# A change to a kernel

A Trainium2 kernel in Tile for eight cores. Each change is traced through the code before it is run; then its result is given, and at the end why.

## The inputs

From the reference program:

~~~python
kernel_name = 'mk_flamingo_gated_d1_seqx_r4_f8da83'
~~~

The reference program's inputs, by name, type and shape, before any split over the cores:

~~~text
x: bfloat16 [64, 128, 256]
ctx_1024: bfloat16 [64, 128, 256]
g_xattn: bfloat16 [1]
g_ffn: bfloat16 [1]
L0_ffn_w_router: bfloat16 [256, 16]
L0_ffn_b_router: bfloat16 [16]
L0_ffn_w1: bfloat16 [1024, 256]
L0_ffn_b1: bfloat16 [1024]
L0_ffn_w2: bfloat16 [256, 1024]
L0_ffn_b2: bfloat16 [256]
~~~

## The kernel

This version passes the check below.

~~~python
import numpy as np
from concourse import bass, mybir
from concourse.libnrt import get_dma_mask_from_physical, logical_to_physical_core_id, PhysicalAddress
BF = mybir.dt.bfloat16
F32 = mybir.dt.float32
ALU = mybir.AluOpType
AF = mybir.ActivationFunctionType
ENG = mybir.EngineType
NB, S, D, H, NH, NE = 8, 128, 256, 1024, 16, 16
NC = 8
BIG = -1.0e30
def input_shard_spec():
    sh = (("core_a", "core_b", "hbm"), None, None)
    return {"x": sh, "ctx_1024": sh}
def _consts(nc):
    import ml_dtypes
    ident = np.eye(128, dtype=np.float32)
    p = np.arange(128)
    par = np.stack([(p // 16) % 2 == 0, (p // 16) % 2 == 1], axis=1).astype(np.float32)
    ind = np.zeros((16, H), np.float32)
    for e in range(NE):
        ind[e, 64 * e:64 * (e + 1)] = 1.0
    return (
        nc.inline_tensor(ident.astype(ml_dtypes.bfloat16), "ident_c"),
        nc.inline_tensor(par, "par_c"),
        nc.inline_tensor(ind.astype(ml_dtypes.bfloat16), "ind_c"),
    )
def kernel(tc, ins, outs):
    nc = tc.nc
    out = outs[0]
    x_d, c_d = ins["x"], ins["ctx_1024"]
    ident_d, par_d, ind_d = _consts(nc)
    with (
        tc.sbuf_pool(name="const", bufs=1) as cp,
        tc.sbuf_pool(name="work", bufs=3) as wp,
        tc.sbuf_pool(name="pt", bufs=3) as ptp,
        tc.psum_pool(name="ps", bufs=2) as sp,
        tc.psum_pool(name="pm", bufs=1) as mp,
    ):
        ident = cp.tile([128, 128], BF, name="ident")
        par = cp.tile([128, 2], F32, name="par")
        ind = cp.tile([128, H], BF, name="ind")
        mks = [cp.tile([128, 128], BF, name=f"mk{i}") for i in range(3)]
        xt = [cp.tile([128, 2, D], BF, name=f"x{i}") for i in range(4)]
        vt = [cp.tile([128, 2, D + 16], BF, name=f"v{i}") for i in range(4)]
        w1n = cp.tile([128, 8, D], BF, name="w1n")
        w2n = cp.tile([128, 2, H], BF, name="w2n")
        wr = cp.tile([128, 2, NE], BF, name="wr")
        br = cp.tile([128, NE], BF, name="br")
        b2 = cp.tile([128, D], BF, name="b2")
        g = cp.tile([128, 2], BF, name="g")
        xv = x_d[:, :, :].rearrange("b s d -> s b d")
        cv = c_d[:, :, :].rearrange("b s d -> s b d")
        w1v = ins["L0_ffn_w1"][:, :].rearrange("(c p) d -> p c d", p=128)
        nc.scalar.dma_start(out=w1n[:, 0:4, :], in_=w1v[:, 0:4, :])
        nc.scalar.preload_act_table_set("natural_log_exp_and_others")
        nc.sync.dma_start(out=xt[0][:, 0, :], in_=xv[:, 0, :])
        nc.sync.dma_start(out=ident[:], in_=ident_d[:, :])
        nc.sync.dma_start(out=vt[0][:, 0, 0:D], in_=cv[:, 0, :])
        nc.sync.dma_start(out=xt[0][:, 1, :], in_=xv[:, 1, :])
        nc.sync.dma_start(out=par[:], in_=par_d[:, :])
        nc.sync.dma_start(out=w1n[:, 4:8, :], in_=w1v[:, 4:8, :])
        nc.sync.dma_start(out=vt[0][:, 1, 0:D], in_=cv[:, 1, :])
        nc.sync.dma_start(out=xt[1][:], in_=xv[:, 2:4, :])
        nc.sync.dma_start(out=w2n[:], in_=ins["L0_ffn_w2"][:, :].rearrange("(c p) h -> p c h", p=128))
        nc.gpsimd.memset(ind[:], 0.0)
        for i in range(4):
            nc.gpsimd.memset(vt[i][:, :, D:D + 16], 1.0)
        nc.gpsimd.dma_start(out=g[:, 0:1], in_=ins["g_xattn"][:].unsqueeze(0).to_broadcast([128, 1]))
        nc.gpsimd.dma_start(out=g[:, 1:2], in_=ins["g_ffn"][:].unsqueeze(0).to_broadcast([128, 1]))
        nc.gpsimd.dma_start(out=wr[:], in_=ins["L0_ffn_w_router"][:, :].rearrange("(c p) e -> p c e", p=128))
        nc.gpsimd.dma_start(out=b2[:], in_=ins["L0_ffn_b2"][:].unsqueeze(0).to_broadcast([128, D]))
        nc.sync.dma_start(out=vt[1][:, :, 0:D], in_=cv[:, 2:4, :])
        nc.sync.dma_start(out=xt[2][:], in_=xv[:, 4:6, :])
        nc.sync.dma_start(out=ind[1:17, :], in_=ind_d[:, :])
        nc.sync.dma_start(out=ind[0:1, :], in_=ins["L0_ffn_b1"][:].unsqueeze(0))
        nc.sync.dma_start(out=br[:], in_=ins["L0_ffn_b_router"][:].unsqueeze(0).to_broadcast([128, NE]))
        nc.sync.dma_start(out=vt[2][:, :, 0:D], in_=cv[:, 4:6, :])
        nc.sync.dma_start(out=xt[3][:], in_=xv[:, 6:8, :])
        nc.sync.dma_start(out=vt[3][:, :, 0:D], in_=cv[:, 6:8, :])
        tg = cp.tile([128, 2], F32, name="tg")
        eps = cp.tile([128, 1], F32, name="eps")
        ones = cp.tile([128, 128], BF, name="ones")
        wrf = cp.tile([128, 2, NE], F32, name="wrf")
        wrh = cp.tile([128, 2, 2, NE], BF, name="wrh")
        w1T = cp.tile([128, 2, H], BF, name="w1T")
        w2T = cp.tile([128, 8, D], BF, name="w2T")
        recv = cp.tile([128, NC, NB, D], BF, name="recv")
        yo = [cp.tile([128, D], BF, name=f"yo{b}") for b in range(NB)]
        mv1 = [cp.tile([128, 2, 2], F32, name=f"mv1_{i}") for i in range(4)]
        nm1 = [cp.tile([128, 2], F32, name=f"nm1_{i}") for i in range(4)]
        rs1 = [cp.tile([128, 2], F32, name=f"rs1_{i}") for i in range(4)]
        xh = [cp.tile([128, D], BF, name=f"xh{b}") for b in range(NB)]
        bank = {"o": "a", "tx": "a", "lp": "a", "mT": "c", "hp0": "b", "tq": "b", "hp1": "c", "y": "d"}
        def mtile(name, tag=None):
            return mp.tile([128, 512], F32, name=name, tag=tag or bank[name])
        def mtile_bf(name, tag=None):
            return mp.tile([128, 1024], BF, name=name, tag=tag or bank[name])
        def X(b):
            return xt[b // 2][:, b % 2, :]
        def V(b):
            return vt[b // 2][:, b % 2, :]
        st = {}
        def ln1_stats_v(i, js=(0, 1)):
            for j in js:
                s6 = wp.tile([128, 6], F32, name="s6")
                nc.vector.bn_stats(s6[:], xt[i][:, j, :])
                nc.vector.bn_aggr(mv1[i][:, j, :], s6[:])
            w = slice(js[0], js[-1] + 1)
            nc.vector.tensor_scalar(nm1[i][:, w], mv1[i][:, w, 0], -1.0, None, ALU.mult)
        def ln1_stats_a(i, js=(0, 1)):
            w = slice(js[0], js[-1] + 1)
            nc.scalar.activation(rs1[i][:, w], mv1[i][:, w, 1], AF.Ln, bias=eps[:])
            nc.scalar.activation(rs1[i][:, w], rs1[i][:, w], AF.Exp, scale=-0.5)
        def ln1_stats(i, js=(0, 1)):
            ln1_stats_v(i, js)
            ln1_stats_a(i, js)
        def mvn(v):
            if ("mvn", v) not in st:
                st["mvn", v] = wp.tile([128, 2, 2], F32, name="mvn")
            return st["mvn", v]
        def ln1_next(b):
            s6 = wp.tile([128, 6], F32, name="s6")
            nc.vector.bn_stats(s6[:], X(b))
            yield
            mv = mvn(b - 4)
            nc.vector.bn_aggr(mv[:, 1, :], s6[:])
            yield
            nm = wp.tile([128, 1], F32, name="nmn")
            nc.vector.tensor_scalar(nm[:], mv[:, 1, 0:1], -1.0, None, ALU.mult)
            st["nm", b] = nm
            yield
        def ln1_apply(b, eng):
            i, j = b // 2, b % 2
            if b >= 4:
                eng.tensor_scalar(xh[b][:], X(b), st.pop(("nm", b))[:], st.pop(("rs", b))[:], ALU.add, ALU.mult)
                return
            eng.tensor_scalar(xh[b][:], X(b), nm1[i][:, j:j + 1], rs1[i][:, j:j + 1], ALU.add, ALU.mult)
        def T_pe(b):
            p = mtile_bf("tq")
            for c in range(2):
                nc.tensor.transpose(p[:, 128 * c:128 * c + 128], xh[b][:, 128 * c:128 * c + 128], ident[:])
            for c in range(2):
                nc.tensor.transpose(p[:, 256 + 128 * c:384 + 128 * c], V(b)[:, 128 * c:128 * c + 128], ident[:])
            st["tq", b] = p
        def T_ev(b):
            p = st.pop(("tq", b))
            kT = wp.tile([128, 2, 128], BF, name="kT")
            qT = wp.tile([128, 2, 2, 128], BF, name="qT")
            pq = p[:, 0:256].rearrange("p (c q) -> p c q", c=2)
            nc.vector.tensor_scalar(qT[:, :, 0, :], pq, par[:, 0:1], None, ALU.mult)
            yield
            nc.vector.tensor_scalar(qT[:, :, 1, :], pq, par[:, 1:2], None, ALU.mult)
            yield
            nc.vector.tensor_copy(kT[:], p[:, 256:512].rearrange("p (c q) -> p c q", c=2))
            st["qk", b] = (qT, kT)
            yield
        def S_pe(b):
            qT, kT = st.pop(("qk", b))
            ss = [sp.tile([128, 8, 128], F32, name="s") for _ in range(2)]
            for c in range(2):
                for t in range(2):
                    for g2 in range(2):
                        r = 32 * (2 * t + g2)
                        nc.tensor.matmul(
                            ss[t][:, 4 * g2 + 2 * c:4 * g2 + 2 * c + 2, :],
                            lhsT=kT[r:r + 32, c, :], rhs=qT[r:r + 32, c, :, :],
                            start=True, stop=True, tile_position=(r, 0))
            for t in range(2):
                st["s", b, t] = ss[t]
        def S_exp(b, t):
            P = ptp.tile([128, 8, 128], BF, name=f"P{t}")
            nc.scalar.activation(P[:], st.pop(("s", b, t))[:], AF.Exp, scale=0.25)
            st["P", b, t] = P
        def S_mask(b, t):
            P = st["P", b, t]
            nc.gpsimd.affine_select(out=P[:], in_=P[:], pattern=[[0, 8], [1, 128]], compare_op=ALU.is_ge,
                                    fill=0.0, base=0, channel_multiplier=-1)
        def PV_pe(b, t):
            if t == 0:
                st["o", b] = mtile("o")
            o = st["o", b]
            P = st.pop(("P", b, t))
            for i in range(8):
                g2, c, eo = (i >> 2) & 1, (i >> 1) & 1, i & 1
                h = 8 * c + 2 * (2 * t + g2) + eo
                rhs = V(b)[:, 16 * h:D + 16].rearrange("p (n d) -> p n d", d=16)[:, ::(16 - h), :]
                nc.tensor.matmul(o[:, 32 * h:32 * h + 32], lhsT=P[:, i, :], rhs=rhs, start=True, stop=True)
        def PV_ev(b):
            o = st.pop(("o", b))
            ov = o[:].rearrange("p (h n d) -> p h n d", h=16, n=2)
            a = wp.tile([128, D], BF, name="a")
            rd = wp.tile([128, 16, 1], F32, name="rd")
            nc.vector.reciprocal(rd[:], ov[:, :, 1, 0:1])
            yield
            nc.vector.scalar_tensor_tensor(a[:].rearrange("p (h d) -> p h d", h=16), ov[:, :, 0, :], tg[:, 0:1],
                                           rd[:].to_broadcast([128, 16, 16]), ALU.mult, ALU.mult)
            yield
            x1 = wp.tile([128, D], BF, name="x1")
            nc.vector.tensor_tensor(x1[:], a[:], X(b), ALU.add)
            st["x1", b] = [x1]
            yield
            s6 = wp.tile([128, 6], F32, name="s6f")
            mv = mvn(b)
            nc.vector.bn_stats(s6[:], x1[:])
            yield
            nc.vector.bn_aggr(mv[:, 0, :], s6[:])
            st["x1", b] += [mv]
            yield
            x1b = wp.tile([128, D], BF, name="x1b")
            nc.vector.tensor_tensor(x1b[:], x1[:], b2[:], ALU.add)
            st["x1b", b] = x1b
            yield
        def PV_rs(b):
            mv = st["x1", b][1]
            n = 2 if b + 4 < NB else 1
            lnv = wp.tile([128, 2], F32, name="lnv")
            rr = wp.tile([128, 2], F32, name="rr")
            r2g = wp.tile([128, 1], F32, name="r2g")
            mk = mks[b % 3]
            nc.scalar.activation(lnv[:, 0:n], mv[:, 0:n, 1], AF.Ln, bias=eps[:])
            nc.scalar.activation(rr[:, 0:n], lnv[:, 0:n], AF.Exp, scale=-0.5)
            r2 = rr[:, 0:1]
            if n == 2:
                st["rs", b + 4] = rr[:, 1:2]
            st["x1", b] += [r2, mk, r2g]
            yield
            nc.scalar.activation(mk[:, 0:1], lnv[:, 0:1], AF.Exp, scale=0.5)
            nc.scalar.activation(mk[:, 32:33], mv[:, 0, 0:1], AF.Copy)
            nc.scalar.activation(r2g[:], rr[:, 0:1], AF.Copy, scale=tg[:, 1:2])
            yield
        def X_pe(b):
            x1 = st["x1", b][0]
            p = mtile_bf("tx")
            for c in range(2):
                nc.tensor.transpose(p[:, 128 * c:128 * c + 128], x1[:, 128 * c:128 * c + 128], ident[:])
            st["tx", b] = p
        def X_ev(b):
            xT = wp.tile([128, 2, 128], BF, name="xT")
            nc.vector.tensor_copy(xT[:], st.pop(("tx", b))[:, 0:256].rearrange("p (c q) -> p c q", c=2))
            st["xT", b] = xT
        def R_pe(b):
            xT = st["xT", b]
            lp = mtile("lp")
            for c in range(2):
                for l in range(2):
                    nc.tensor.matmul(lp[:, 0:16], lhsT=xT[:, c, :], rhs=wrh[:, l, c, :], start=(c + l == 0),
                                     stop=(c + l == 2))
            st["lp", b] = lp
        def R_ev(b):
            _, _, r2, mk, _ = st["x1", b]
            lg = wp.tile([128, 16], F32, name="lg")
            nc.vector.scalar_tensor_tensor(lg[:], st.pop(("lp", b))[:, 0:16], r2, br[:], ALU.mult, ALU.add)
            yield
            m8 = wp.tile([128, 8], F32, name="m8")
            nc.vector.max(m8[:], lg[:])
            yield
            nc.vector.tensor_scalar(mk[:, 1:17], lg[:], m8[:, 3:4], BIG, ALU.is_lt, ALU.mult)
            yield
        def M_pe(b):
            p = mtile_bf("mT")
            nc.tensor.transpose(p[:, 0:128], st["x1", b][3][:], ident[:])
            st["mT", b] = p
        def M_ev(b):
            mT = wp.tile([128, 128], BF, name="mTs")
            nc.vector.tensor_copy(mT[:], st.pop(("mT", b))[:, 0:128])
            st["mTs", b] = mT
        def F1_pe(b, half, jjs=(0, 1, 2, 3)):
            xT, mT = st["xT", b], st["mTs", b]
            if jjs[0] == 0:
                st["hp", b, half] = mtile(f"hp{half}")
            hp = st["hp", b, half]
            for jj in jjs:
                j = 4 * half + jj
                for c in range(2):
                    nc.tensor.matmul(hp[:, 128 * jj:128 * jj + 128], lhsT=w1T[:, c, 128 * j:128 * j + 128],
                                     rhs=xT[:, c, :], start=(c == 0), stop=False)
                nc.tensor.matmul(hp[:, 128 * jj:128 * jj + 128], lhsT=ind[:, 128 * j:128 * j + 128], rhs=mT[:],
                                 start=False, stop=True)
        def F1_ev(b, half):
            hT = wp.tile([128, 4, 128], BF, name=f"hT{half}")
            nc.scalar.activation(hT[:], st.pop(("hp", b, half))[:].rearrange("p (j q) -> p j q", j=4), AF.Relu)
            st["hT", b, half] = hT
        def F2_pe(b, half):
            if half == 0:
                st["y", b] = mtile("y")
            hT = st.pop(("hT", b, half))
            for jj in range(4):
                j = 4 * half + jj
                nc.tensor.matmul(st["y", b][:, 0:256], lhsT=hT[:, jj, :], rhs=w2T[:, j, :], start=(j == 0), stop=(j == 7))
        def F2_ev(b):
            _, _, _, _, r2g = st.pop(("x1", b))
            nc.vector.scalar_tensor_tensor(yo[b][:], st.pop(("y", b))[:, 0:256], r2g[:], st.pop(("x1b", b))[:], ALU.mult, ALU.add)
        def W1(k):
            p = mtile_bf("tw", "cd"[k])
            for c in range(2):
                for j in range(4):
                    nc.tensor.transpose(p[:, 512 * c + 128 * j:512 * c + 128 * j + 128],
                                        w1n[:, 4 * k + j, 128 * c:128 * c + 128], ident[:])
            yield
            nc.vector.tensor_copy(w1T[:, :, 512 * k:512 * k + 512], p[:].rearrange("p (c h) -> p c h", c=2))
            yield
        def W2(j2):
            p = mtile_bf("tw", "c")
            for jj in range(4):
                j = 4 * j2 + jj
                for c in range(2):
                    nc.tensor.transpose(p[:, 256 * jj + 128 * c:256 * jj + 128 * c + 128],
                                        w2n[:, c, 128 * j:128 * j + 128], ident[:])
            yield
            dst, src = w2T[:, 4 * j2:4 * j2 + 4, :], p[:].rearrange("p (j d) -> p j d", j=4)
            if j2 == 0:
                nc.scalar.copy(dst, src)
            else:
                nc.vector.tensor_copy(dst, src)
            yield
        def WS(k):
            p = mtile("ws", "d")
            for c in range(2):
                nc.tensor.matmul(p[:], lhsT=ones[:], rhs=w1T[:, c, 512 * k:512 * k + 512], start=(c == 0),
                                 stop=(c == 1))
            yield
            nc.scalar.activation(ind[32:33, 512 * k:512 * k + 512], p[32:33, :], AF.Copy, scale=-256.0)
            yield
        def WR():
            p = mtile("wc", "b")
            for c in range(2):
                nc.tensor.matmul(p[:, 0:16], lhsT=ones[:], rhs=wr[:, c, :], start=(c == 0), stop=(c == 1))
            yield
            for c in range(2):
                nc.vector.tensor_tensor(wrf[:, c, :], wr[:, c, :], p[:, 0:16], ALU.subtract)
            nc.vector.tensor_copy(wrh[:, 0, :, :], wrf[:])
            nc.vector.tensor_tensor(wrh[:, 1, :, :], wrf[:], wrh[:, 0, :, :], ALU.subtract)
            yield
        def gates():
            nc.vector.tensor_scalar(tg[:], tg[:], 1.0, None, ALU.add)
            nc.vector.reciprocal(tg[:], tg[:])
            nc.vector.tensor_scalar(tg[:], tg[:], -2.0, 1.0, ALU.mult, ALU.add)
        ovw = out[:, :, :].rearrange("(r b) s d -> s r b d", r=NC)
        phys = [logical_to_physical_core_id(n) for n in range(128)]
        def send(b):
            for arm in tc.SwitchCoreId([ENG.Pool, ENG.SP], n=128):
                r = arm.logical % 8
                root = phys[arm.logical - r]
                if r:
                    pa = PhysicalAddress.from_phys(root)
                    cc.remote_dma(recv[:, r, b, :], yo[b][:], remote_sem=cc.sems[b], pid=pa.pnc,
                                  routing_id=pa.rid, dma_engine_mask=get_dma_mask_from_physical(int(arm), root))
                else:
                    if b == 0:
                        cc.wait_entry_barrier(synchronizes=[])
                    nc.sync.dma_start(out=ovw[:, 0, b, :], in_=yo[b][:])
                    inc = sum(bin(get_dma_mask_from_physical(phys[arm.logical + q], root)).count("1")
                              for q in range(1, 8))
                    cc.wait_inc(cc.sems[b], inc, acquire=[recv[:, 1:8, b, :]])
                    nc.sync.dma_start(out=ovw[:, 1:8, b, :], in_=recv[:, 1:8, b, :])
        with tc.collective(replica_groups=[list(range(8))], shared_outs=[recv[:]], sems=NB) as cc:
            with tc.manual_schedule(engines={ENG.PE, ENG.Activation, ENG.DVE, ENG.Pool}):
                nc.vector.memset(eps[:], 1e-5)
                for m in mks:
                    nc.gpsimd.memset(m[:], 0.0)
                nc.vector.memset(ones[:], 1.0 / 256)
                def go(g, n=9):
                    for _ in range(n):
                        if next(g, 1):
                            break
                w10, w11, w20, w21, ws0, ws1, wc = W1(0), W1(1), W2(0), W2(1), WS(0), WS(1), WR()
                w10, w11, w20, w21, ws0, ws1, wc = W1(0), W1(1), W2(0), W2(1), WS(0), WS(1), WR()
                ln1_stats(0, (0,))
                ln1_apply(0, nc.vector)
                ln1_stats(0, (1,))
                T_pe(0)
                go(w10, 1)
                go(T_ev(0))
                ln1_apply(1, nc.vector)
                go(w10, 1)
                S_pe(0)
                S_exp(0, 0)
                S_mask(0, 0)
                nc.scalar.activation(tg[:], g[:], AF.Exp, scale=2.0)
                S_exp(0, 1)
                S_mask(0, 1)
                T_pe(1)
                go(w11, 1)
                go(T_ev(1))
                gates()
                go(w11, 1)
                S_pe(1)
                S_exp(1, 0)
                go(wc, 1)
                ln1_stats(1)
                ln1_apply(2, nc.gpsimd)
                S_mask(1, 0)
                S_exp(1, 1)
                ln1_apply(3, nc.gpsimd)
                S_mask(1, 1)
                go(wc, 1)
                go(ws0)
                PV_pe(0, 0)
                PV_pe(0, 1)
                go(w20)
                T_pe(2)
                pv = PV_ev(0)
                te = T_ev(2)
                ln = ln1_next(4)
                go(pv, 1)
                go(ln, 1)
                go(pv, 1)
                go(ln, 1)
                go(pv, 1)
                go(ln, 1)
                X_pe(0)
                go(te, 1)
                go(pv, 1)
                go(te, 1)
                go(pv, 1)
                X_ev(0)
                go(te, 1)
                rs = PV_rs(0)
                go(rs, 1)
                S_pe(2)
                R_pe(0)
                re = R_ev(0)
                S_exp(2, 0)
                S_mask(2, 0)
                go(ln1_next(5))
                T_pe(3)
                te = T_ev(3)
                go(re, 1)
                go(te, 1)
                go(re, 1)
                go(te, 1)
                go(re, 1)
                go(te, 1)
                go(rs, 1)
                go(ws1, 1)
                go(w21, 1)
                go(ws1, 1)
                S_exp(2, 1)
                nc.vector.tensor_scalar(b2[:], b2[:], tg[:, 1:2], None, ALU.mult)
                go(w21, 1)
                M_pe(0)
                M_ev(0)
                go(ln1_next(6))
                go(pv)
                for v in range(1, NB + 1):
                    hv, hs, ht = v < NB, v + 2 < NB, v + 3 < NB
                    pv = te = re = rs = iter(())
                    if hv:
                        PV_pe(v, 0)
                        PV_pe(v, 1)
                        pv = PV_ev(v)
                    go(pv, 3)
                    F1_pe(v - 1, 0)
                    F1_ev(v - 1, 0)
                    if v + 3 < NB:
                        ln1_apply(v + 3, nc.gpsimd)
                    if v + 1 < NB:
                        S_mask(v + 1, 1)
                    if v >= 3:
                        send(v - 3)
                    if hs:
                        S_pe(v + 2)
                    F1_pe(v - 1, 1, (0, 1))
                    if not hs:
                        F1_pe(v - 1, 1, (2, 3))
                    if hv:
                        X_pe(v)
                        go(pv, 2)
                        if v == 1:
                            go(ln1_next(7))
                        X_ev(v)
                        rs = PV_rs(v)
                        go(rs, 1)
                    if hs:
                        F1_pe(v - 1, 1, (2, 3))
                    else:
                        F2_pe(v - 1, 0)
                    F1_ev(v - 1, 1)
                    go(rs, 1)
                    if hs:
                        S_exp(v + 2, 0)
                        S_mask(v + 2, 0)
                        S_exp(v + 2, 1)
                    if ht:
                        T_pe(v + 3)
                        te = T_ev(v + 3)
                    if hv:
                        R_pe(v)
                        re = R_ev(v)
                    go(te, 1)
                    go(re, 1)
                    go(te, 1)
                    go(re, 1)
                    go(te, 1)
                    go(re, 1)
                    go(pv)
                    if hs:
                        F2_pe(v - 1, 0)
                    F2_pe(v - 1, 1)
                    if hv:
                        M_pe(v)
                        M_ev(v)
                    F2_ev(v - 1)
                send(NB - 2)
                send(NB - 1)
~~~

## The check

Each version is built for the chip and then run in the instruction-level simulator with its race detector on. The run must end, and the outputs must be finite and agree with the reference within bounds. A version can fail by a data race, a semaphore race, a deadlock, NaN or inf, wrong values, a read of memory that it has not written, or a refusal by the build. The simulator fills memory that was never written with NaN and refuses most reads of bytes that still belong to an earlier tile. Tile gives a tile its slot at its first write; tiles of one tag take their slots in the order in which the code first writes them, while other ready work may be reordered; a deadlock over slots is found when the kernel is built.

## Change 1, to the kernel above

~~~diff
--- before.py
+++ after.py
@@ -9,6 +9,7 @@
 NB, S, D, H, NH, NE = 8, 128, 256, 1024, 16, 16
 NC = 8
 BIG = -1.0e30
+LIM = 300.0
 def input_shard_spec():
     sh = (("core_a", "core_b", "hbm"), None, None)
     return {"x": sh, "ctx_1024": sh}
@@ -213,7 +214,7 @@
             yield
         def PV_rs(b):
             mv = st["x1", b][1]
-            n = 2 if b + 4 < NB else 1
+            n = 2 if b + 4 < NB and ("nm", b + 4) in st else 1
             lnv = wp.tile([128, 2], F32, name="lnv")
             rr = wp.tile([128, 2], F32, name="rr")
             r2g = wp.tile([128, 1], F32, name="r2g")
@@ -288,9 +289,10 @@
             for jj in range(4):
                 j = 4 * half + jj
                 nc.tensor.matmul(st["y", b][:, 0:256], lhsT=hT[:, jj, :], rhs=w2T[:, j, :], start=(j == 0), stop=(j == 7))
-        def F2_ev(b):
+        def F2_ev(b, dst=None):
+            dst = yo[b][:] if dst is None else dst
             _, _, _, _, r2g = st.pop(("x1", b))
-            nc.vector.scalar_tensor_tensor(yo[b][:], st.pop(("y", b))[:, 0:256], r2g[:], st.pop(("x1b", b))[:], ALU.mult, ALU.add)
+            nc.vector.scalar_tensor_tensor(dst, st.pop(("y", b))[:, 0:256], r2g[:], st.pop(("x1b", b))[:], ALU.mult, ALU.add)
         def W1(k):
             p = mtile_bf("tw", "cd"[k])
             for c in range(2):
@@ -336,6 +338,65 @@
             nc.vector.tensor_scalar(tg[:], tg[:], 1.0, None, ALU.add)
             nc.vector.reciprocal(tg[:], tg[:])
             nc.vector.tensor_scalar(tg[:], tg[:], -2.0, 1.0, ALU.mult, ALU.add)
+        def S_safe(b, t):
+            qT, kT = st["qk", b]
+            s = sp.tile([128, 8, 128], F32, name="s")
+            for g2 in range(2):
+                r = 32 * (2 * t + g2)
+                for c in range(2):
+                    for eo in range(2):
+                        nc.tensor.matmul(s[:, 4 * g2 + 2 * c + eo, :], lhsT=qT[r:r + 32, c, eo, :],
+                                         rhs=kT[r:r + 32, c, :], start=True, stop=True, tile_position=(r, 0))
+            sc = ptp.tile([128, 8, 128], F32, name="sc")
+            nc.vector.tensor_copy(sc[:], s[:])
+            nc.gpsimd.affine_select(out=sc[:], in_=sc[:], pattern=[[0, 8], [-1, 128]], compare_op=ALU.is_ge,
+                                    fill=-3.0e38, base=0, channel_multiplier=1)
+            nm = wp.tile([128, 8], F32, name="nmx")
+            nc.vector.tensor_reduce(nm[:], sc[:], mybir.AxisListType.X, ALU.max)
+            nc.vector.tensor_scalar(nm[:], nm[:], -0.25, None, ALU.mult)
+            Q = ptp.tile([128, 8, 128], BF, name="Q")
+            for i in range(8):
+                nc.scalar.activation(Q[:, i, :], sc[:, i, :], AF.Exp, bias=nm[:, i:i + 1], scale=0.25)
+            p = mtile_bf("qt", "d")
+            for i in range(8):
+                nc.tensor.transpose(p[:, 128 * i:128 * i + 128], Q[:, i, :], ident[:])
+            P = ptp.tile([128, 8, 128], BF, name=f"P{t}")
+            nc.vector.tensor_copy(P[:], p[:].rearrange("p (i q) -> p i q", i=8))
+            st["P", b, t] = P
+        def fallback():
+            for b in range(NB):
+                T_pe(b)
+                for _ in T_ev(b):
+                    pass
+                for t in range(2):
+                    S_safe(b, t)
+                del st["qk", b]
+                PV_pe(b, 0)
+                PV_pe(b, 1)
+                for _ in PV_ev(b):
+                    pass
+                X_pe(b)
+                X_ev(b)
+                for _ in PV_rs(b):
+                    pass
+                R_pe(b)
+                for _ in R_ev(b):
+                    pass
+                M_pe(b)
+                M_ev(b)
+                for h in range(2):
+                    F1_pe(b, h)
+                    F1_ev(b, h)
+                for h in range(2):
+                    F2_pe(b, h)
+                F2_ev(b, yall[:, b, :])
+            with tc.collective(replica_groups=[list(range(8))], shared_outs=[recv[:]], sems=1) as c2:
+                c2.remote_dma_broadcast_einops(recv[:].rearrange("p r b d -> p r (b d)"),
+                                               yall[:].rearrange("p b d -> p (b d)"), remote_sem=c2.sems[0],
+                                               repeat="R p f -> S p R f")
+                c2.wait_inc(c2.sems[0], 16, acquire=[recv[:]])
+            for r in range(NC):
+                nc.sync.dma_start(out=ovw[:, r, :, :], in_=recv[:, r, :, :])
         ovw = out[:, :, :].rearrange("(r b) s d -> s r b d", r=NC)
         phys = [logical_to_physical_core_id(n) for n in range(128)]
         def send(b):
@@ -354,7 +415,37 @@
                               for q in range(1, 8))
                     cc.wait_inc(cc.sems[b], inc, acquire=[recv[:, 1:8, b, :]])
                     nc.sync.dma_start(out=ovw[:, 1:8, b, :], in_=recv[:, 1:8, b, :])
-        with tc.collective(replica_groups=[list(range(8))], shared_outs=[recv[:]], sems=NB) as cc:
+        ctr = cp.tile([128, 2, D], BF, name="ctr")
+        flag = cp.tile([128, 32], BF, name="flag")
+        flags = cp.tile([128, NC, 32], BF, name="flags")
+        yall = cp.tile([128, NB, D], BF, name="yall")
+        fi = cp.tile([1, 1], mybir.dt.int32, name="fi")
+        def guard_amax(i):
+            src = vt[i][:, :, 0:D]
+            if i == 1:
+                nc.gpsimd.tensor_tensor(ctr[:], src, vt[0][:, :, 0:D], ALU.abs_max)
+            else:
+                nc.gpsimd.tensor_tensor(ctr[:], ctr[:], src, ALU.abs_max)
+        def guard_flag():
+            m = wp.tile([128, D], BF, name="gm")
+            q = wp.tile([128, D], F32, name="gq")
+            h = wp.tile([128, NH], F32, name="gh")
+            hm = wp.tile([128, 1], F32, name="ghm")
+            nc.vector.tensor_tensor(m[:], ctr[:, 0, :], ctr[:, 1, :], ALU.abs_max)
+            nc.vector.tensor_tensor(q[:], m[:], m[:], ALU.mult)
+            nc.vector.tensor_reduce(h[:], q[:].rearrange("p (h d) -> p h d", h=NH), mybir.AxisListType.X, ALU.add)
+            nc.vector.tensor_reduce(hm[:], h[:], mybir.AxisListType.X, ALU.max)
+            nc.vector.tensor_scalar(flag[:], hm[:].to_broadcast([128, 32]), LIM, None, ALU.is_gt)
+        def guard_send():
+            cc.remote_dma_broadcast_einops(flags[:], flag[:], remote_sem=cc.sems[NB], repeat="R p f -> S p R f")
+        def guard_any():
+            cc.wait_inc(cc.sems[NB], 16, acquire=[flags[:]])
+            p = mtile("fl", "b")
+            nc.tensor.matmul(p[0:1, 0:256], lhsT=ones[:, 0:1], rhs=flags[:].rearrange("p r f -> p (r f)"), start=True, stop=True)
+            fs = wp.tile([1, 1], F32, name="fs")
+            nc.vector.tensor_reduce(fs[:], p[0:1, 0:256], mybir.AxisListType.X, ALU.add)
+            nc.vector.tensor_scalar(fi[:], fs[:], 0.0, None, ALU.is_gt)
+        with tc.collective(replica_groups=[list(range(8))], shared_outs=[recv[:], flags[:]], sems=NB + 1) as cc:
             with tc.manual_schedule(engines={ENG.PE, ENG.Activation, ENG.DVE, ENG.Pool}):
                 nc.vector.memset(eps[:], 1e-5)
                 for m in mks:
@@ -502,5 +593,16 @@
                         M_pe(v)
                         M_ev(v)
                     F2_ev(v - 1)
+                    if v <= 3:
+                        guard_amax(v)
+                    if v == 3:
+                        guard_flag()
+                    if v == 4:
+                        guard_send()
+                    if v == 7:
+                        guard_any()
                 send(NB - 2)
                 send(NB - 1)
+        unsafe = nc.values_load(fi[0:1, 0:1], min_val=0, max_val=1)
+        with tc.If(unsafe > 0):
+            fallback()
~~~

### Trace

1. The diff, hunk by hunk.
   - `LIM = 300.0` is a new constant.
   - `PV_rs`: `n` is 2 only if `("nm", b + 4) in st`.
   - `F2_ev`: gains an optional `dst`.
   - `S_safe`: PSUM tags `s` and `d`; new `ptp` tags `sc`, `Q`; existing `P0`/`P1`; `wp` tag `nmx`.
   - `fallback`: reruns the stages from `T_pe` on for b = 0..7, with `S_safe` for the scores, through the shared dictionary `st`, then opens a second collective on `recv`.
   - New const tiles: `ctr`, `flag`, `flags`, `yall`, `fi`.
   - Guard functions: `wp` tags `gm`, `gq`, `gh`, `ghm`, `fs`; PSUM tag `b`; semaphore index `NB` = 8.
   - The collective now has `sems=NB + 1` and shares `flags`.
   - The loop calls the guards at v = 1, 2, 3, 4, 7; afterwards come `values_load` and `tc.If`.

2. Does the new condition in `PV_rs` change the main path? `PV_rs(0)` first steps after three `go(ln, 1)` on `ln1_next(4)`, whose third section sets `st["nm", 4]`. `ln1_next(5)` and `ln1_next(6)` run before the loop. `ln1_next(7)` runs at v=1, before `PV_rs(3)`. The pop of `("nm", b)` in `ln1_apply(v + 3)` comes one trip after `PV_rs(v)` asked for v+4. So n stays 2 for b = 0..3. In the fallback every `nm` key has been popped, so n = 1. No change to the main path.

3. `F2_ev` with `dst=None` still writes `yo[b][:]`. In the fallback it writes `yall[:, b, :]`, [128, 256] BF, the same shape. It closes.

4. Space. PSUM: `s` is 4 KiB × 2 = 4 banks, and tags a, b, c, d are 4 banks; the new `fl` and `qt` reuse b and d, giving 8 of 8. `qt` is 1024 BF = 2 KiB, one bank. SBUF grows by `sc` 3 × 4 KiB, `Q` 3 × 2 KiB, `yall` 4 KiB and small tiles, against a const pool near 70 KiB; the Trainium skill gives about 208 KiB usable. No shortage.

5. The guard data. v=1: `ctr` gets the abs_max of `vt[1]` and `vt[0]`; v=2 and v=3 fold in `vt[2]`, `vt[3]`. All operands are SBUF on GpSimd, which the skill requires of that engine. `guard_flag` at v=3 reads `ctr` after the last fold. `h` per head is a sum of 16 squares, `hm` is [128,1], and `flag` is 32 columns of 0 or 1. `flags` is 8 × 32 = 256 columns, matching `p[0:1, 0:256]`. The matmul has K=128, M=1 with `ones` = 1/256, so its sum is positive exactly if some flag is set. `fi` is written before `values_load`. Values close.

6. Does tag `b` order hold around `fl`? At v=7 `hp0` of b=6 is read by `F1_ev(6, 0)` earlier in the trip, and the next `b` tile is `hp0` of b=7 at v=8. `fl` is written and read in between. It closes.

7. `S_safe` arithmetic. `lhsT=qT` puts q on partitions and k on the free axis; the select keeps partition − column ≥ 0, that is k ≤ q. The maximum times −0.25 is the bias with scale 0.25, so exponents are at most 0. The transpose returns k on partitions, as `PV_pe` wants. `qk` is read twice and then deleted. It closes.

8. Which tiles does `fallback` take out of `st`? Candidates: `tq`, `qk`, `P`, `o`, `x1`, `x1b`, `tx`, `lp`, `mT`, `hp`, `hT` and `y` are newly assigned for each b before use. `xT` and `mTs` are never popped, but `X_ev` and `M_ev` reassign them before `R_pe` and `F1_pe` read them. One is different: `mvn(v)` runs `if ("mvn", v) not in st:` and otherwise returns the stored tile. No line pops or deletes a `mvn` key, neither in the old code nor in the printed `fallback`.

9. So what does `PV_ev(0)` in the fallback get? `mv = mvn(b)` finds key ("mvn", 0) from the main path's `ln1_next(4)` and returns that old tile. `nc.vector.bn_aggr(mv[:, 0, :], s6[:])` writes it and `PV_rs(0)` reads `mv[:, 0:1, 1]` and `mv[:, 0, 0:1]`. The same holds for b = 1..7: eight old tiles are accessed again inside the `tc.If`.

10. Slots for that tag. `wp` has `bufs=3` and all eight carry tag `mvn`. First writes in the main path: tile 0 in `ln1_next(4)`, tile 1 in `ln1_next(5)`, tile 2 in `ln1_next(6)`, tile 3 in `ln1_next(7)` at v=1, then tiles 4 to 7 in `PV_ev(4..7)`. Tiles 0, 1, 2 fill the three slots. Tile 3 needs a slot given back by tile 0, 1 or 2. A tile's release depends on all its accessors, and the last accessors of tiles 0, 1 and 2 are now the fallback's `bn_aggr` and activations.

11. Can the fallback run first? It stands under `tc.If(unsafe > 0)`, and `unsafe` is loaded from `fi`, written by `guard_any` at v=7. On DVE the manual schedule keeps `ln1_next(7)` at v=1 ahead of `guard_any`. So `bn_aggr(mv[:, 1, :])` for tile 3 waits for a release that needs the If block, and the block needs DVE past that same instruction. The circle closes at build, and whether the branch is taken on the drawn data does not matter.

12. Could the old tile count as already released? Then the fallback would write a tile whose slot belongs to a later one, a different failure; but the access is traced like any other and releases cover every accessor, so the circle is the reading the code supports.

13. Remaining places. `guard_send` and the second collective depend on helper bodies that are not printed, such as the engine of the wait and the increment of 16; no verdict rests on them. `fallback` reuses `recv` after the first collective has ended; `recv` is a const tile, so no slot question arises.

14. Weighing: the guard arithmetic and the main schedule hold. The certain fault is the cached `mvn` tile, whose life is stretched across the whole main path with only three slots for eight tiles. It should be met while building, as a slot deadlock at tile 3, before any data is computed. A builder refusal over an unprinted helper is the lesser possibility.

Verdict before the run: it deadlocks (chance of passing: 7 in 100).

### Result

The version was refused by the build.

~~~text
AssertionError: tensor_tensor on nc.gpsimd: abs_max with in0 dt.bfloat16, in1 dt.bfloat16 and out dt.bfloat16 has no Pool-engine datapath: with a floating-point out the Pool engine runs only pow, or add, subtract and mult on floating-point inputs (neuron-cc: NCC_IBIR766 "the Pool engine only supports pow/add/subtract/mult for float TensorTensor", or NCC_IXCG966 / NCC_IXCG083 when in0 is a 32- or 64-bit integer); use nc.vector.tensor_tensor
~~~

## Trying a fix

The message refuses `abs_max` on `nc.gpsimd` with two bfloat16 inputs and a bfloat16 out: for a floating-point out that engine runs only pow, add, subtract and mult. Both `tensor_tensor` calls of `guard_amax` have this form, at v = 1 and at v = 2, 3; step 5 asked only where their operands lie. No other Pool line uses that operation, and `guard_flag` already takes its `abs_max` on `nc.vector`. A repair needs the same maximum on an engine that has it, so both calls move there and every folded value stays. The build stopped before the fallback was traced. Steps 8 to 11 name a second fault there, the `mvn` tile fetched again from `st`; dropping the key at the start of each b gives the fallback a tile of its own.

~~~diff
--- before.py
+++ after.py
@@ -366,4 +366,5 @@
         def fallback():
             for b in range(NB):
+                st.pop(("mvn", b), None)
                 T_pe(b)
                 for _ in T_ev(b):
@@ -424,7 +425,7 @@
             src = vt[i][:, :, 0:D]
             if i == 1:
-                nc.gpsimd.tensor_tensor(ctr[:], src, vt[0][:, :, 0:D], ALU.abs_max)
+                nc.vector.tensor_tensor(ctr[:], src, vt[0][:, :, 0:D], ALU.abs_max)
             else:
-                nc.gpsimd.tensor_tensor(ctr[:], ctr[:], src, ALU.abs_max)
+                nc.vector.tensor_tensor(ctr[:], ctr[:], src, ALU.abs_max)
         def guard_flag():
             m = wp.tile([128, D], BF, name="gm")
~~~

The three folds run on the engine the message names, ahead of `guard_flag` in the same queue, and tile 3 of `mvn` no longer waits for an accessor inside the If. No tile or space is added in the main path; the fallback takes fresh `mvn` slots in turn. The risk left is in helpers whose bodies are not printed: the flag broadcast beside `wait_entry_barrier(synchronizes=[])`, and a collective opened inside `tc.If`. That keeps the odds moderate. Chance of passing: 55 in 100.

The patched version stopped with an error in the simulator.

~~~text
concourse.bass_interp.WorkerFailure: Worker process crashed during simulation: 1 (exit code 1), 2 (exit code 1), 3 (exit code 1), 4 (exit code 1), 5 (exit code 1), 6 (exit code 1), 7 (exit code 1), 8 (exit code 1)
Worker 1 raised NotImplementedError: DVE TensorTensor wait:S[DMAHW2_88]>=32 out=[dt.bfloat16@ctr_193_set:[[512, 128], [1, 512]]] in=[dt.bfloat16@v1_120_set:[[544, 128], [272, 2], [1, 256]], dt.bfloat16@v0_119_set:[[544, 128], [272, 2], [1, 256]]] op=AluOpType.abs_max  update:S[DVE_88]++1 layer=timed_kernel: abs_max has no VectorE implementation on trn2 (neuron-cc rejects it); use GpSimd
(The other workers' errors are in this exception's `raised`, and on stderr.)
~~~

### A second try, on top of the first

The first try cured only the refusal by the build: that message and any slot deadlock over `mvn` are gone, but its choice of engine fell short. Worker 1 now reports that `abs_max` has no VectorE implementation on trn2, at the `tensor_tensor` into `ctr` from `v1` and `v0`, the v = 1 call of `guard_amax`. Its hint to use GpSimd meets the first refusal, since all three operands are bfloat16. The `abs_max` in `guard_flag` is the same slip, and likely would stop next. A repair can form the magnitude from operations that the printed code already uses: a multiplication by -1.0 and a maximum. Each context tile gives max(-x, x), exact in bfloat16; `ctr` starts from `vt[0]` and takes the maximum with each later tile. `guard_flag` then joins two nonnegative halves, so a plain maximum suffices.

~~~diff
--- before.py
+++ after.py
@@ -425,7 +425,10 @@
             src = vt[i][:, :, 0:D]
             if i == 1:
-                nc.vector.tensor_tensor(ctr[:], src, vt[0][:, :, 0:D], ALU.abs_max)
-            else:
-                nc.vector.tensor_tensor(ctr[:], ctr[:], src, ALU.abs_max)
+                nc.vector.tensor_scalar(ctr[:], vt[0][:, :, 0:D], -1.0, None, ALU.mult)
+                nc.vector.tensor_tensor(ctr[:], ctr[:], vt[0][:, :, 0:D], ALU.max)
+            ng = wp.tile([128, 2, D], BF, name="ng")
+            nc.vector.tensor_scalar(ng[:], src, -1.0, None, ALU.mult)
+            nc.vector.tensor_tensor(ng[:], ng[:], src, ALU.max)
+            nc.vector.tensor_tensor(ctr[:], ctr[:], ng[:], ALU.max)
         def guard_flag():
             m = wp.tile([128, D], BF, name="gm")
@@ -433,5 +436,5 @@
             h = wp.tile([128, NH], F32, name="gh")
             hm = wp.tile([128, 1], F32, name="ghm")
-            nc.vector.tensor_tensor(m[:], ctr[:, 0, :], ctr[:, 1, :], ALU.abs_max)
+            nc.vector.tensor_tensor(m[:], ctr[:, 0, :], ctr[:, 1, :], ALU.max)
             nc.vector.tensor_tensor(q[:], m[:], m[:], ALU.mult)
             nc.vector.tensor_reduce(h[:], q[:].rearrange("p (h d) -> p h d", h=NH), mybir.AxisListType.X, ALU.add)
~~~

No `abs_max` is left, and multiplication and maximum on `nc.vector` keep the guard's value exactly. The new tag `ng` takes 1 KiB per partition in each of three slots, well inside the space left, and each tile is spent before the next begins. The build now passes with the fallback in it, so the remaining risk is at run time: the flag broadcast and its entry barrier, the load of `fi`, or a race that the earlier stop hid. Chance of passing: 70 in 100.

The patched version passed the check.

The run confirms that the patched version builds and meets the check; it was not run on a chip. The patch cures the fault. It gives up the folds on Pool: eleven instructions on `nc.vector` stand for three `nc.gpsimd` ones. The `mvn` line was not tested alone, so "any slot deadlock over `mvn`" being gone does not show that one existed. No output shows whether the fallback branch was taken.

## Why change 1 failed

Two rules decide, and both come from the messages. The Pool engine computes a two-tensor operation with a floating-point output only for pow, add, subtract and mult. VectorE on trn2 has no two-tensor `abs_max` at all. So a two-tensor `abs_max` on bfloat16 context tiles has no place on either engine, and the guard's value has to be made from other operations.

Three lines of the change broke these rules. The two folds of `guard_amax` broke the first on `nc.gpsimd` and would break the second on `nc.vector`. The line of `guard_flag` that joins `ctr[:, 0, :]` and `ctr[:, 1, :]` broke the second as the change was written; it did not stop a run itself.

Before the change nothing met either rule: the kernel had no `nc.gpsimd.tensor_tensor`, and its calls of `nc.vector.tensor_tensor` used only `ALU.add` and `ALU.subtract`.

On a chip. The build refuses this version, so no program exists and nothing reaches a chip.

The trace in hindsight. Step 5 went wrong. It closes the folds with "All operands are SBUF on GpSimd, which the skill requires of that engine". That checks the memory only and takes for granted that the engine computes the operation. It passes over the same operation on `nc.vector` in `guard_flag` as well. The rules are known from the two messages, but the printed code shows where to ask: the passing kernel before the change has no `abs_max` and no `nc.gpsimd.tensor_tensor`.

The forecast rested on steps 8 to 11, the `mvn` tiles kept in `st`. The refusal came as the instruction was made, before `fallback` was traced, so no run shows a slot deadlock there. The patched version drops each `mvn` key in `fallback` and so does not have that reuse; the second fault is likely real, but not run. Step 14 ranked a builder refusal below it, and only over unprinted helpers. Its words "the guard arithmetic and the main schedule hold" carry the miss of step 5 on: the guard's own `abs_max` lines do not hold.

To carry over. When a change adds a `tensor_tensor`, or moves one to another engine, with an operation that the kernel did not yet use on that engine, check the operation as well as the memory: by the messages Pool accepts only pow, add, subtract and mult for a floating-point output, and VectorE on trn2 has no `abs_max`.
